# A change to a kernel

A Trainium2 kernel in raw Bass. Each change is traced through the code before it is run; then its result is given, and at the end why.

## The inputs

From the reference program:

~~~python
kernel_name = 'mk_conv_attn_hybrid_d2_conv_nchw384_r4_2e5aeb'
~~~

The reference program's inputs, by name, type and shape:

~~~text
x: float32 [32, 96, 32, 32]
L0_conv_qkv_w: float32 [96, 288]
L0_conv_proj_w: float32 [96, 96]
L0_conv_proj_b: float32 [96]
L0_conv_ln_g: float32 [96]
L0_conv_ln_b: float32 [96]
L0_conv_fc1_w: float32 [96, 384]
L0_conv_fc1_b: float32 [384]
L0_conv_fc2_w: float32 [384, 96]
L0_conv_fc2_b: float32 [96]
L1_attn_Wk: float32 [96, 96]
L1_attn_Wq: float32 [96, 96]
L1_attn_Wv: float32 [96, 96]
L1_attn_Wp: float32 [96, 96]
L1_attn_bp: float32 [96]
L1_ffn_W1: float32 [384, 96]
L1_ffn_b1: float32 [384]
L1_ffn_W2: float32 [96, 384]
L1_ffn_b2: float32 [96]
~~~

## The kernel

This version passes the check below. Parts that the changes do not touch are left out, as marked.

~~~python
import concourse.bass as bass
from concourse import mybir
from contextlib import ExitStack
import math
FP32 = mybir.dt.float32
BF16 = mybir.dt.bfloat16
U32 = mybir.dt.uint32
ALU = mybir.AluOpType
ACT = mybir.ActivationFunctionType
AX = mybir.AxisListType
BATCH, C, SIDE = 32, 96, 32
L = SIDE * SIDE
P = 128
TILES = L // P
BANK = 512
# ... lines 16 to 19 left out
HEADS, HD = 6, C // 6
ROWS = L * C // HD
NHEADS = BATCH * HEADS
PW = 3 * HD // 2
PACK = PW + HD + PW
STACK = 6 * HD
# ... lines 26 to 28 left out
NEG = -1.0e30
def _bcast(ap, axis, n):
    ap = ap.unsqueeze(axis)
    shape = list(ap.shape)
    shape[axis] = n
    return ap.broadcast_to(shape)
def _above(sem_wait, sem, value):
    if not isinstance(value, int) or value > 0:
        sem_wait(sem, value)
def _constants(nc, ctx):
    def sb(name, shape, dt=FP32):
        return ctx.enter_context(nc.sbuf_tensor(name, shape, dt))
    w = {}
    w["ident"] = sb("ident", [P, P])
    w["ident_bf"] = sb("ident_bf", [P, P], BF16)
    w["mask_queries"] = sb("mask_queries", [P, P], BF16)
# ... lines 45 to 62 left out
def prepare(nc, w, A):
    ctx = ExitStack()
    with ctx:
        def sb(name, shape, dt=FP32):
            return ctx.enter_context(nc.sbuf_tensor(name, shape, dt))
        def sem(name):
            return ctx.enter_context(nc.semaphore(name))
# ... lines 70 to 95 left out
        bank = [ctx.enter_context(nc.psum_tensor(f"prep{i}", [P, BANK], FP32)) for i in range(8)]
# ... lines 97 to 121 left out
        with nc.Block() as block:
# ... lines 123 to 129 left out
            def _(pool):
# ... lines 131 to 134 left out
                link(pool.affine_select(out=w["ident"][:, :], in_=w["ident"][:, :], compare_op=ALU.not_equal,
                                        fill=1.0, base=0, pattern=[[-1, P]], channel_multiplier=1), 2)
                link(pool.memset(w["ident_bf"][:, :], 0.0), 3)
                link(pool.affine_select(out=w["ident_bf"][:, :], in_=w["ident_bf"][:, :], compare_op=ALU.not_equal,
                                        fill=1.0, base=0, pattern=[[-1, P]], channel_multiplier=1), 4)
                link(pool.memset(w["mask_queries"][:, :], 0.0), 5)
                link(pool.affine_select(out=w["mask_queries"][:, :], in_=w["mask_queries"][:, :],
                                        compare_op=ALU.is_ge, fill=NEG, base=0, pattern=[[-1, P]],
                                        channel_multiplier=1), 6)
                n = 6
                for name, size, value in (("group_mean", GN_CH, 1.0 / GN_CH),
# ... lines 146 to 148 left out
                    link(pool.affine_select(out=v, in_=v, compare_op=ALU.is_ge, fill=0.0, base=0,
                                            pattern=[[-size, C // size], [0, size]], channel_multiplier=1), n + 2)
                    link(pool.affine_select(out=v, in_=v, compare_op=ALU.is_ge, fill=0.0, base=size - 1,
                                            pattern=[[size, C // size], [0, size]], channel_multiplier=-1), n + 3)
                    n += 3
                link(pool.memset(w["centre"][:, :], -1.0 / C), n + 1)
                link(pool.affine_select(out=w["centre"][:, :], in_=w["centre"][:, :], compare_op=ALU.not_equal,
                                        fill=1.0 - 1.0 / C, base=0, pattern=[[-1, C]], channel_multiplier=1), n + 2)
# ... lines 157 to 205 left out
            def _(pe):
# ... lines 207 to 218 left out
                for k in range(CHUNKS):
                    mm = pe.transpose(bank[7][:, k * C:(k + 1) * C], w2_raw[:, k * P:(k + 1) * P], idn[0:C, 0:C])
# ... lines 221 to 227 left out
def _pipeline(eng, body, items, stages, unroll, ahead=0):
    first = -(-(stages + 2) // unroll) * unroll
    count = (items - ahead - first) // unroll
    last = first + count * unroll
    def peeled(i):
        body(i, i % unroll, i // unroll, lambda s: 0 <= i - s < items)
    for i in range(-ahead, first):
        peeled(i)
    with eng.Fori(0, count) as k:
        for r in range(unroll):
            body(k * unroll + (first + r), r, k + first // unroll, lambda s: True)
    for i in range(last, items + stages - 1):
        peeled(i)
def _dmas(lap, slot, back, slots):
    return (lap + ((slot - back) // slots + 1)) * 16
def conv_block(nc, w, x_in, x1, rows):
    with ExitStack() as ctx:
        def sb(name, shape, dt=FP32):
            return ctx.enter_context(nc.sbuf_tensor("cb_" + name, shape, dt))
        def sem(name):
            return ctx.enter_context(nc.semaphore("cb_" + name))
        X = sb("x", [C, 2, L])
        XR = sb("x_again", [C, 2, L])
        X1 = sb("x1", [C, 2, L])
        XS = sb("xs", [C, 2, L])
# ... lines 253 to 256 left out
        QKV = sb("qkv", [P, 2, TILES, 4 * C])
# ... lines 258 to 264 left out
        KH = sb("k_hat", [P, 2, TILES, C])
        XN = sb("xn", [P, 2, TILES, C])
# ... lines 267 to 272 left out
        OH = sb("o_hat", [P, TILES, C])
        AM = sb("attn_matrix", [C, C])
        MM = sb("query_matrix", [C, C])
        XNT = sb("xn_t", [C, L])
        OHT = sb("o_hat_t", [C, L])
# ... lines 278 to 288 left out
        pq, pt, pf, po = (ctx.enter_context(nc.psum_tensor("cb_ps_" + n, [P, 2 * BANK], FP32))
                          for n in ("qkv", "turn", "hidden", "out"))
        KV, M_, G_ = po[0:C, 0:C], po[0:C, C:2 * C], po[0:C, 2 * C:2 * C + 3]
# ... lines 292 to 300 left out
        S = {n: sem(n) for n in names}
        def halves(ps):
            return ps[:, :].rearrange("p (a n) -> p a n", a=2)[:, :, 0:4 * C]
        with nc.Block() as block:
            @block.sync
            def _(sp):
                def body(i, r, lap, on):
# ... lines 308 to 326 left out
            def _(dve):
                def body(i, r, lap, on):
# ... lines 329 to 365 left out
                    if on(1):
                        dve.wait_ge(S["squares"], 2 * i)
                        dve.tensor_reduce(VS[:, :], SQ[:, :, 2 * C:3 * C], AX.X, ALU.add)
                        dve.tensor_reduce(NS[:, :, :],
                                          SQ[:, :, 0:2 * C].rearrange("p t (h d) -> p t h d", d=LIN_DIM),
                                          AX.X, ALU.add).then_inc(S["norm_sums"], 1)
# ... lines 372 to 375 left out
                        dve.tensor_tensor(XN[:, q, :, :], QKV[:, q, :, 3 * C:4 * C], _bcast(XRS[:, :], 2, C),
                                          ALU.mult).then_inc(S["xn_ready"], 1)
                        dve.tensor_tensor(KH[:, q, :, :].rearrange("p t (h d) -> p t h d", d=LIN_DIM),
                                          QKV[:, q, :, C:2 * C].rearrange("p t (h d) -> p t h d", d=LIN_DIM),
                                          _bcast(KR[:, :, :], 3, LIN_DIM), ALU.mult).then_inc(S["khat_ready"], 1)
                    if on(-1):
                        dve.wait_ge(x_loaded[q], _dmas(lap, r, -1, 2))
                        for a in range(2):
                            dve.bn_stats(STATS[:, a, :], X[:, q, a * BANK:(a + 1) * BANK]).then_inc(S["bn_parts"], 1)
                        dve.wait_ge(S["bn_parts"], 2 * i + 4)
                        _above(dve.wait_ge, S["g_done"], i + 1)
                    if on(3):
                        dve.wait_ge(S["out_done"], i - 2)
                        dve.wait_ge(xr_loaded[q], _dmas(lap, r, 3, 2))
                        _above(dve.wait_ge, x1_stored[q], _dmas(lap, r, 5, 2))
                        _above(dve.wait_ge, S["a_psum"], TILES * (i - 4))
                        dve.scalar_tensor_tensor(out=X1[:, q, :], in0=po[0:C, :], scalar=w["out_bias"][:, 0:1],
                                                 in1=XR[:, q, :], op0=ALU.add, op1=ALU.add).then_inc(S["x1_ready"], 1)
                    if on(-1):
                        dve.bn_aggr(MV[:, 0:2], STATS[:, :, :]).then_inc(S["bn_done"], 1)
                        dve.wait_ge(S["bn_done"], i + 2)
                        dve.scalar_tensor_tensor(out=MV[:, 2:3], in0=MV[:, 0:1], scalar=MV[:, 0:1], in1=MV[:, 1:2],
                                                 op0=ALU.mult, op1=ALU.add).then_inc(S["mv_ready"], 1)
                    if on(2):
                        dve.wait_ge(S["u_done"], i - 1)
                        dve.wait_ge(S["qv_ready"], i - 1)
                        _above(dve.wait_ge, S["ohat_ready"], i - 2)
# ... lines 403 to 406 left out
                    if on(0):
# ... lines 408 to 410 left out
                        _above(dve.wait_ge, S["u_done"], i - 1)
                        dve.tensor_scalar(XS[:, r, :], X[:, r, :], GS[:, 0:1], GV[:, 2:3], ALU.subtract,
                                          ALU.mult).then_inc(S["xs_ready"], 1)
                _pipeline(dve, body, BATCH, 7, 2, ahead=1)
            @block.gpsimd
            def _(pool):
                def body(i, r, lap, on):
                    q = (r + 1) % 2
                    if on(3):
                        pool.wait_ge(S["o_scale"], i - 2)
                        _above(pool.wait_ge, S["oht_psum"], i - 3)
                        pool.tensor_tensor(OH[:, :, :].rearrange("p t (h d) -> p (t h) d", d=LIN_DIM),
                                           O[:, :, :].rearrange("p t (h d) -> p (t h) d", d=LIN_DIM),
                                           _bcast(OI[:, :], 2, LIN_DIM), ALU.mult).then_inc(S["ohat_ready"], 1)
                    if on(5):
                        pool.wait_ge(S["a_scale"], i - 4)
                        _above(pool.wait_ge, rows_stored[q], _dmas(lap, r, 7, 2))
                        v = PK[:, q, :, PW:PW + HD].bitcast(FP32).rearrange("p (t j) d -> p t j d", j=HEADS)
                        pool.tensor_tensor(v, AQKV[:, q, :, 2 * C:3 * C].rearrange("p t (j d) -> p t j d", d=HD),
                                           _bcast(_bcast(ASC[:, q, :], 2, HEADS), 3, HD),
                                           ALU.mult).then_inc(S["v_ready"], 1)
                        pool.wait_ge(S["high_ready"], i - 4)
                        _above(pool.wait_ge, S["low_ready"], i - 5)
                        pool.tensor_tensor(AR1[:, :, :, :], AQK[:, :, :, :], part(q, 0),
                                           ALU.subtract).then_inc(S["rest_ready"], 1)
                    if on(1):
                        pool.wait_ge(S["norm_roots"], 2 * i)
                        pool.tensor_tensor(QV[:, q, :, :].rearrange("p t (h d) -> p t h d", d=LIN_DIM),
                                           QKV[:, q, :, 2 * C:3 * C].rearrange("p t (h d) -> p t h d", d=LIN_DIM),
                                           _bcast(NR[:, q, :, 0:8], 3, LIN_DIM), ALU.mult).then_inc(S["qv_ready"], 1)
                    if on(5):
                        pool.tensor_tensor(part(q, 1), AQK[:, :, :, :], part(q, 0),
                                           ALU.subtract).then_inc(S["mid_ready"], 1)
                _pipeline(pool, body, BATCH, 7, 2)
            @block.scalar
            def _(act):
                def body(i, r, lap, on):
# ... lines 448 to 451 left out
                    if on(2):
                        act.wait_ge(S["xnt_psum"], i - 1)
                        act.activation(XNT[:, :], pt[0:C, :], ACT.Copy).then_inc(S["xnt_ready"], 1)
# ... lines 455 to 461 left out
                    if on(1):
                        for t in range(TILES):
                            act.wait_ge(S["qkv_psum"], 8 * (i - 1) + t + 1)
                            act.activation(QKV[:, q, t, :], pq[:, (t % 2) * BANK:(t % 2) * BANK + 4 * C],
                                           ACT.Copy).then_inc(S["qkv_copied"], 1)
# ... lines 467 to 470 left out
                    if on(3):
                        act.wait_ge(S["oht_psum"], i - 2)
                        act.activation(OHT[:, :], pt[0:C, :], ACT.Copy).then_inc(S["oht_ready"], 1)
                    if on(5):
                        act.wait_ge(S["qk_ready"], i - 4)
                        _above(act.wait_ge, rows_stored[q], _dmas(lap, r, 7, 2))
                        act.activation(part(q, 0), AQK[:, :, :, :], ACT.Copy).then_inc(S["high_ready"], 1)
# ... lines 478 to 486 left out
                    if on(2):
                        for k in range(CHUNKS):
                            for a in range(2):
                                act.wait_ge(S["fc1_psum"], 6 * (i - 2) + 2 * k + a + 1)
                                act.activation(HT[:, r, k, a * BANK:(a + 1) * BANK], pf[:, a * BANK:(a + 1) * BANK],
                                               ACT.Silu, bias=w["fc1_bias"][:, k:k + 1]).then_inc(S["hid_ready"], 1)
                    if on(4):
                        for t in range(TILES):
                            act.wait_ge(S["a_psum"], TILES * (i - 4) + t + 1)
                            if t == 0:
                                _above(act.wait_ge, S["v_ready"], i - 5)
                                _above(act.wait_ge, S["a_sums"], i - 4)
                            act.activation(AQKV[:, r, t, :], pq[:, (t % 2) * BANK:(t % 2) * BANK + 3 * C], ACT.Copy)
                            act.activation(ASQ[:, t, :], pq[:, (t % 2) * BANK + 3 * C:(t % 2) * BANK + 4 * C],
                                           ACT.Square).then_inc(S["a_copied"], 1)
                _pipeline(act, body, BATCH, 7, 2)
            @block.tensor
            def _(pe):
                def hidden(i, k):
                    for a in range(2):
                        if k:
                            pe.wait_ge(S["hid_ready"], 6 * (i - 2) + 2 * k + a - 1)
                        pe.matmul(pf[:, a * BANK:(a + 1) * BANK], w["fc1"][:, k * P:(k + 1) * P],
                                  XNT[:, a * BANK:(a + 1) * BANK], start=True, stop=True).then_inc(S["fc1_psum"], 1)
                def body(i, r, lap, on):
                    q = (r + 1) % 2
                    if on(2):
                        pe.wait_ge(S["xn_ready"], i - 1)
                        _above(pe.wait_ge, S["oht_ready"], i - 3)
                        for t in range(TILES):
                            mm = pe.transpose(pt[0:C, t * P:(t + 1) * P], XN[:, r, t, :], w["ident"][:, :])
                        mm.then_inc(S["xnt_psum"], 1)
# ... lines 519 to 521 left out
                    if on(2):
                        for t in range(TILES):
                            mm = pe.matmul(KV, KH[:, r, t, :], QKV[:, r, t, 2 * C:3 * C], start=(t == 0),
                                           stop=(t == TILES - 1))
                        mm.then_inc(S["kv_done"], 1)
# ... lines 527 to 530 left out
                    if on(1):
                        pe.wait_ge(S["xs_ready"], i)
                        for t in range(TILES):
# ... lines 534 to 539 left out
                            pe.matmul(pq[:, (t % 2) * BANK:(t % 2) * BANK + 4 * C], XS[:, q, t * P:(t + 1) * P],
# ... lines 541 to 545 left out
                    if on(3):
# ... lines 547 to 549 left out
                        for t in range(TILES):
                            mm = pe.transpose(pt[0:C, t * P:(t + 1) * P], OH[:, t, :], w["ident"][:, :])
                        mm.then_inc(S["oht_psum"], 1)
                    if on(2):
                        pe.wait_ge(S["xnt_ready"], i - 1)
                        _above(pe.wait_ge, S["o_ready"], i - 2)
                        hidden(i, 0)
                    if on(3):
                        if on(2):
                            pe.wait_ge(S["m_ready"], i - 1)
                        for a in range(2):
                            half = slice(a * BANK, (a + 1) * BANK)
                            for k in range(CHUNKS):
                                pe.matmul(po[0:C, half], w["fc2"][:, k, :], HT[:, q, k, half], start=(k == 0),
                                          stop=False)
                            if a == 0:
                                pe.wait_ge(S["oht_ready"], i - 2)
                            mm = pe.matmul(po[0:C, half], w["proj"][:, :], OHT[:, half], start=False, stop=True)
                        mm.then_inc(S["out_done"], 1)
                    if on(2):
                        hidden(i, 1)
                        hidden(i, 2)
                    if on(4):
                        for t in range(TILES):
                            if t >= 2:
                                pe.wait_ge(S["a_copied"], 8 * (i - 4) + t - 1)
                            elif on(1):
                                pe.wait_ge(S["qkv_copied"], 8 * (i - 1) + t + 7)
                            elif on(5):
                                pe.wait_ge(S["a_copied"], 8 * (i - 5) + t + 7)
                            pe.matmul(pq[:, (t % 2) * BANK:(t % 2) * BANK + 4 * C], X1[:, r, t * P:(t + 1) * P],
                                      w["w_attn"][:, :], start=True, stop=True).then_inc(S["a_psum"], 1)
                    if on(2):
                        pe.wait_ge(S["m_ready"], i - 1)
                        pe.wait_ge(S["hid_ready"], 6 * (i - 1))
                        for t in range(TILES):
                            c0 = (t // 4) * BANK + (t % 4) * C
                            mm = pe.matmul(pf[:, c0:c0 + C], XS[:, r, t * P:(t + 1) * P], MM[:, :], start=True,
                                           stop=True)
                        mm.then_inc(S["u_done"], 1)
                _pipeline(pe, body, BATCH, 7, 2)
def _score_units():
    half = TILES // 2
    units = [[(kb, kb, 1) for kb in range(half)], [(kb, kb, 1) for kb in range(half, TILES)]]
    units += [[(kb, half, half)] for kb in range(half)]
    units += [[(kb, kb + 1, half - 1 - kb), (TILES - 2 - kb, TILES - 1 - kb, kb + 1)] for kb in range(half - 1)]
    return units
def _quarter(qb):
    half = TILES // 2
    return qb if qb < half else TILES - 1 - qb
def causal_attention(nc, w, rows, att):
# ... lines 601 to 620 stand in the diff
        def pb(name, shape, dt=FP32):
            return ctx.enter_context(nc.psum_tensor("at_ps_" + name, shape, dt))
        def sem(name):
            return ctx.enter_context(nc.semaphore("at_" + name))
        ST = sb("stacks", [P, SLOTS, TILES, PACK], U32)
        SPREAD = sb("spread", [P, SLOTS, 2, TILES, P], BF16)
        TURNED = sb("turned", [P, SLOTS, 2, TILES, P], BF16)
# ... lines 628 to 636 stand in the diff
        RC = sb("recip", [P, TILES])
# ... lines 638 to 655 stand in the diff
        with nc.Block() as block:
            @block.sync
            def _(sp):
                def body(i, r, lap, on):
                    if on(0):
                        _above(sp.wait_ge, S["spread"], i)
                        sp.dma_start(ST[:, r, :, :], src[i]).then_inc(loaded[r], 16)
                    if on(1):
                        q = (r - 1) % SLOTS
                        if not on(0):
                            sp.wait_ge(S["spread"], i)
# ... lines 667 to 679 stand in the diff
            def _(pool):
                pool.memset(V[:, :, :, HD:VW], 0.0).then_inc(S["zeros_set"], 1)
                pool.wait_ge(S["zeros_set"], 1)
                pool.memset(V[:, :, :, HD:HD + 1], 1.0)
                pool.memset(SPREAD[:, :, :, :, STACK:P], 0.0).then_inc(S["ends_set"], 1)
                pool.wait_ge(S["ends_set"], 1)
                pool.memset(SPREAD[:, :, 0, :, STACK:STACK + 2], 1.0)
# ... lines 687 to 692 stand in the diff
                        _above(pool.wait_ge, turned_in[r], _dmas(lap, r, SLOTS, SLOTS))
                        v = ST[:, r, :, PW:PW + HD].bitcast(FP32)
                        pool.tensor_tensor(V[:, r, :, 0:HD], v, ONE[:, :, :].broadcast_to([P, TILES, HD]), ALU.mult)
                        k, q = ST[:, r, :, 0:PW], ST[:, r, :, PW + HD:PACK]
                        ks, qs = (SPREAD[:, r, m, :, 0:STACK].bitcast(U32) for m in range(2))
                        h = HD // 2
                        pool.tensor_copy(ks[:, :, 0:3 * h], k)
                        pool.tensor_copy(ks[:, :, 3 * h:5 * h], k[:, :, 0:2 * h])
                        pool.tensor_copy(ks[:, :, 5 * h:6 * h], k[:, :, 0:h])
                        pool.tensor_copy(qs[:, :, 0:3 * h].rearrange("p t (m d) -> p t m d", m=3),
                                         q[:, :, 0:h].rearrange("p t (m d) -> p t m d", m=1)
                                         .broadcast_to([P, TILES, 3, h]))
                        pool.tensor_copy(qs[:, :, 3 * h:5 * h].rearrange("p t (m d) -> p t m d", m=2),
# ... lines 706 to 750 stand in the diff
                        mm = pe.matmul(pk[:, bank_k, c0:c0 + n * P], KT[:, slot, kb * P:(kb + 1) * P],
                                       QT[:, slot, q0 * P:(q0 + n) * P], start=(c0 == 0), stop=True,
                                       skip_group_check=True)
                        c0 += n * P
                    mm.then_inc(S["k_scores"], 1)
                def values(h, slot, v):
                    u = (v + DIAG) % NU
                    if u < DIAG:
                        pe.wait_ge(S["masked"], h + 1)
# ... lines 760 to 863 stand in the diff
    with ExitStack() as ctx:
        def sb(name, shape, dt=FP32):
            return ctx.enter_context(nc.sbuf_tensor("ff_" + name, shape, dt))
        def sem(name):
            return ctx.enter_context(nc.semaphore("ff_" + name))
        AR = sb("att_rows", [P, 2, TILES, C])
        X1 = sb("x1", [C, 2, L])
        AT = sb("att_t", [C, L])
        X2 = sb("x2", [C, GB, L])
        SQ = sb("squares", [P, TILES, C])
        VS = sb("var_sums", [P, TILES])
        VR = sb("var_roots", [P, TILES])
        SCALE = sb("scale", [P, TILES])
        XN = sb("xn", [P, 2, TILES, C])
        XNT = sb("xn_t", [C + 1, L])
        Y1 = sb("hidden", [P, GB, CHUNKS, L])
        Y2 = sb("ffn", [C, GB, L])
        OUT = sb("out", [C, 2, L])
        G1, G2 = sb("max1", [P, GB * CHUNKS]), sb("max2", [C, GB])
        ROW = sb("row_of_ones", [1, P])
        M1, M2 = sb("group_max1", [P, 4]), sb("group_max2", [C, 4])
        pt, py, pc, pf = (ctx.enter_context(nc.psum_tensor("ff_ps_" + n, [P, 2 * BANK], FP32))
                          for n in ("turn", "out", "centred", "hidden"))
        xc = pc[:, :].rearrange("p (a n) -> p a n", a=2)[:, :, 0:4 * C]
        a_loaded = [sem(f"att_loaded{i}") for i in range(2)]
        x_loaded = [sem(f"x1_loaded{i}") for i in range(2)]
        stored = [sem(f"stored{i}") for i in range(2)]
        names = ("ones_set att_turned att_copied y_done x2_ready xc_done squares var_sums var_roots scale xn_ready "
                 "xn_turned xnt_ready y1_psum y1_copied y1_max max1 all_max1 scale1 gelu h_ready y2_psum y2_ready "
                 "y2_max max2 all_max2 scale2 limited out_ready").split()
        S = {n: sem(n) for n in names}
        def groups(eng, body):
            body(0, lambda j: j, GB)
            with eng.Fori(1, GROUPS) as g:
                body(g, lambda j: g * GB + j, GB)
            body(GROUPS, lambda j: GROUPS * GB + j, REST)
        def first(g):
            return isinstance(g, int) and g == 0
        with nc.Block() as block:
            @block.sync
            def _(sp):
                def load(j, entry):
                    sp.dma_start(AR[:, j % 2, :, :], att[entry].rearrange("(t p) c -> p t c", p=P)
                                 ).then_inc(a_loaded[j % 2], 16)
                    sp.dma_start(X1[:, j % 2, :], x1[entry]).then_inc(x_loaded[j % 2], 16)
                def body(g, n, size):
                    for j in range(GB):
                        if not first(g):
                            sp.wait_ge(S["out_ready"], n(j + 1) - GB)
                            sp.dma_start(y_out[n(j) - GB], OUT[:, j % 2, :]).then_inc(stored[j % 2], 16)
                        if size == GB:
                            sp.wait_ge(S["att_turned"], n(j + 1))
                            sp.wait_ge(S["x2_ready"], n(j + 1))
                            load(j, n(j + 2))
                    if size == REST:
                        for j in range(REST):
                            sp.wait_ge(S["x2_ready"], n(j + 1))
                            sp.dma_start(y_out[n(j)], X2[:, j, :]).then_inc(stored[j % 2], 16)
                load(0, 0)
                load(1, 1)
                groups(sp, body)
                for r in range(2):
                    sp.wait_ge(stored[r], 16 * (BATCH // 2))
            @block.tensor
            def _(pe):
                pe.wait_ge(S["ones_set"], 2)
                def body(g, n, size):
                    full = size == GB
                    def hidden(j, k):
                        for a in range(2):
                            if k or j:
                                pe.wait_ge(S["y1_copied"], 6 * n(j) + 2 * k + a - 1)
                            pe.matmul(pf[:, a * BANK:(a + 1) * BANK], w["w1"][:, k * P:(k + 1) * P],
                                      XNT[:, a * BANK:(a + 1) * BANK], start=True, stop=True
# ... lines 938 to 943 left out
                    def spread_max(M, name, all_name, g):
                        parts = M.shape[0]
                        pe.wait_ge(S[name], 2 * g + 2)
                        pe.matmul(pc[0:parts, BANK:BANK + 1], ROW[:, 0:parts], M[0:1, 1:2], start=True, stop=True
                                  ).then_inc(S[all_name], 1)
                    for j in range(size + 2):
                        if full and j >= 2:
                            pe.wait_ge(S["xn_ready"], n(j - 1))
                            for t in range(TILES):
                                mm = pe.transpose(pt[0:C, t * P:(t + 1) * P], XN[:, j % 2, t, :], w["ident"][:, :])
                            mm.then_inc(S["xn_turned"], 1)
                        if full and 1 <= j <= size:
                            pe.wait_ge(S["x2_ready"], n(j))
                            for t in range(TILES):
                                c0 = (t // 4) * BANK + (t % 4) * C
                                mm = pe.matmul(pc[:, c0:c0 + C], X2[:, j - 1, t * P:(t + 1) * P], w["centre"][:, :],
                                               start=True, stop=True)
                            mm.then_inc(S["xc_done"], 1)
                        if j < size:
# ... lines 963 to 965 left out
                            for t in range(TILES):
                                mm = pe.transpose(pt[0:C, t * P:(t + 1) * P], AR[:, j % 2, t, :], w["ident"][:, :])
                            mm.then_inc(S["att_turned"], 1)
# ... lines 969 to 973 left out
                        if j < size:
# ... lines 975 to 979 left out
                            for a in range(2):
                                half = slice(a * BANK, (a + 1) * BANK)
                                mm = pe.matmul(py[0:C, half], w["wp"][:, :], AT[:, half], start=True, stop=True)
                            mm.then_inc(S["y_done"], 1)
# ... lines 984 to 992 left out
                    for j in range(size):
# ... lines 994 to 996 left out
                        for k in range(CHUNKS):
                            pe.wait_ge(S["h_ready"], 3 * n(j) + k + 1)
                            for a in range(2):
                                half = slice(a * BANK, (a + 1) * BANK)
                                mm = pe.matmul(banks[0:C, half], w["w2"][:, k, :], Y1[:, j, k, half], start=(k == 0),
                                               stop=(k == CHUNKS - 1))
                        mm.then_inc(S["y2_psum"], 1)
                groups(pe, body)
            @block.scalar
            def _(act):
                def body(g, n, size):
                    full = size == GB
                    for j in range(size + 2):
                        if full and j >= 2:
                            act.wait_ge(S["xn_turned"], n(j - 1))
                            act.activation(XNT[0:C, :], pt[0:C, :], ACT.Copy).then_inc(S["xnt_ready"], 1)
                        if j < size:
                            act.wait_ge(S["att_turned"], n(j + 1))
                            act.activation(AT[:, :], pt[0:C, :], ACT.Copy).then_inc(S["att_copied"], 1)
# ... lines 1016 to 1022 left out
                        if full and j >= 2:
                            for k in range(CHUNKS):
                                for a in range(2):
                                    act.wait_ge(S["y1_psum"], 6 * n(j - 2) + 2 * k + a + 1)
                                    act.activation(Y1[:, j - 2, k, a * BANK:(a + 1) * BANK],
                                                   pf[:, a * BANK:(a + 1) * BANK], ACT.Copy
# ... lines 1029 to 1042 left out
            def _(dve):
                dve.memset(ROW[:, :], 1.0).then_inc(S["ones_set"], 1)
                dve.memset(XNT[C:C + 1, :], 1.0).then_inc(S["ones_set"], 1)
                def group_scale(g, entry, peak, maxima, M, name, all_name, scale_name):
                    dve.wait_ge(S[peak], entry)
                    dve.tensor_reduce(M[:, 0:1], maxima[:, :], AX.X, ALU.max).then_inc(S[name], 1)
                    dve.wait_ge(S[all_name], 2 * g + 1)
                    dve.tensor_reduce(M[0:1, 1:2], pc[0:1, 0:M.shape[0]], AX.X, ALU.max).then_inc(S[name], 1)
# ... lines 1051 to 1055 left out
                def body(g, n, size):
# ... lines 1057 to 1062 left out
                    def output(j):
# ... lines 1064 to 1066 left out
                        if j >= 2:
                            dve.wait_ge(stored[j % 2], (g * (GB // 2) + (j // 2 - GB // 2)) * 16)
                        dve.scalar_tensor_tensor(out=OUT[:, j % 2, :], in0=Y2[:, j, :], scalar=-LIMIT,
                                                 in1=X2[:, j, :], op0=ALU.max, op1=ALU.add
                                                 ).then_inc(S["out_ready"], 1)
# ... lines 1072 to 1074 left out
                    for j in range(max(size + 2, GB)):
                        if not first(g) and j < GB:
                            output(j)
                        if full and 1 <= j <= size:
                            q = (j - 1) % 2
                            dve.wait_ge(S["squares"], n(j))
                            dve.tensor_reduce(VS[:, :], SQ[:, :, :], AX.X, ALU.add).then_inc(S["var_sums"], 1)
# ... lines 1082 to 1089 left out
                        if j < size:
                            dve.wait_ge(S["y_done"], n(j + 1))
                            if not first(g):
                                dve.wait_ge(S["out_ready"], n(j + 1) - GB)
# ... lines 1094 to 1147 left out
~~~

## The check

Each version is built for the chip and then run in the instruction-level simulator with its race detector on. The run must end, and the outputs must be finite and agree with the reference within bounds. A version can fail by a data race, a semaphore race, a deadlock, NaN or inf, wrong values, a read of memory that it has not written, or a refusal by the build. The simulator fills memory that was never written with NaN and refuses most reads of bytes that still belong to an earlier tile.

## Change 1, to the kernel above

~~~diff
--- before.py
+++ after.py
@@ -601,20 +601,23 @@
     scale = C ** -0.5
     UNITS = _score_units()
     NU = len(UNITS)
-    QUNITS = [(qb, k0, min(BANK, (qb + 1) * P - k0)) for qb in range(TILES)
-              for k0 in range(0, (qb + 1) * P, BANK)]
-    NQ = len(QUNITS)
-    SLOTS = 4
     DIAG = 2
+    HALF = TILES // 2
     RING = NU - DIAG
+    SLOTS = 6
     BATCH_UNITS = 3
-    QBANKS, KBANKS = 3, 2
-    LAG = 4
-    VALUES_LAG = LAG + 2
-    MAX_TURN, OUT_TURN = 3, 8
+    KBANKS = 2
+    QBANKS = 4
+    QROWS = [(7, 0), (6, 2), (5, 0), (4, 2), (3, 0), (2, 1), (1, 2), (0, 3)]
+    QFREE = [-2, 0, 1, 2, 3, 3, 4, 4]
+    NQ = len(QROWS)
+    QSTEP = [0, 1, 2, 3, 5, 6, 7, 8]
+    LAG = 8
+    VALUES_LAG = LAG + 4
+    MAX_TURN, MAX_COPY, MAX_SEND = 3, 3, 4
+    OUT_COPY, OUT_TURN = 3, 6
+    OUT_QROW = 6
     VW = 32
-    OUT_QUNIT = -(-NQ * (OUT_TURN + 1) // NU) - 1
-    HALF = TILES // 2
     with ExitStack() as ctx:
         def sb(name, shape, dt=FP32):
             return ctx.enter_context(nc.sbuf_tensor("at_" + name, shape, dt))
@@ -628,9 +631,9 @@
         V = sb("v", [P, SLOTS, TILES, VW])
         KT = TURNED[:, :, 0, :, :].rearrange("p s t n -> p s (t n)")
         QT = TURNED[:, :, 1, :, :].rearrange("p s t n -> p s (t n)")
-        MX = sb("unit_max", [P, 2, TILES, 2])
-        NM = sb("neg_max", [P, TILES])
-        MP = sb("max_parts", [P, TILES, 32], BF16)
+        NM = sb("neg_max", [P, 2, TILES])
+        MP = sb("max_parts", [P, 2, P], BF16)
+        MT = sb("max_rows", [2 * TILES, 2, P], BF16)
         PR = sb("probs", [P, RING, BANK])
         DP = sb("diag_probs", [P, 2, DIAG, BANK])
         TICK = sb("tick", [P, 2])
@@ -638,18 +641,18 @@
         ONE = sb("one", [P, 1, 1])
         OT = sb("out_t", [P, 2 * P])
         AT = sb("att", [P, SLOTS, TILES, HD])
-        pq = pb("queries", [P, QBANKS, BANK])
+        pq = pb("queries", [P, QBANKS * BANK])
         pk = pb("keys", [P, KBANKS, BANK])
-        pv = pb("values", [P, 2, BANK])
+        pv = pb("values", [P, 2 * P])
         bank = pb("turn", [P, BANK])
-        turned = bank[:, :].bitcast(BF16)
-        out_t = [pv[:, i, 0:2 * P] for i in range(2)]
+        max_ps = bank[:, 2 * P:2 * P + P // 2].bitcast(BF16)
         out_ps = bank[:, 0:2 * P].rearrange("p (t d) -> p t d", d=VW)
         loaded = [sem(f"loaded{i}") for i in range(SLOTS)]
         stored = [sem(f"stored{i}") for i in range(SLOTS)]
         turned_in = [sem(f"turned_in{i}") for i in range(SLOTS)]
-        names = ("zeros_set one_set ends_set masked max_set parts_set spread q_scores unit_max head_max "
-                 "max_high max_parts max_turned max_ready k_scores probs values out_copied out_turned recip out_ready").split()
+        max_in = [sem(f"max_in{i}") for i in range(SLOTS)]
+        names = ("zeros_set one_set ends_set parts_set masked spread q_scores row_max max_high max_parts max_turned "
+                 "max_copied k_scores probs values out_copied out_turned recip out_ready").split()
         S = {n: sem(n) for n in names}
         src = rows.rearrange("b l (j n) -> (b l j) n", n=PACK).rearrange("(h t p) n -> h p t n", t=TILES, p=P)
         dst = att.rearrange("b l (j d) -> (b l j) d", d=HD).rearrange("(h t p) d -> h p t d", t=TILES, p=P)
@@ -667,13 +670,13 @@
                         sp.dma_start_transpose(TURNED[:, q, :, :, :].rearrange("p m t n -> p (m t) n"),
                                                SPREAD[:, q, :, :, :].rearrange("p m t n -> p (m t n)")
                                                ).then_inc(turned_in[q], 16)
-                    if on(5):
-                        q = (r - 5) % SLOTS
-                        sp.wait_ge(S["out_ready"], i - 4)
-                        sp.dma_start(dst[i - 5][:, 0:HALF, :], AT[:, q, 0:HALF, :]).then_inc(stored[q], 16)
-                        sp.dma_start(dst[i - 5][:, HALF:TILES, :], AT[:, q, TILES - 1:HALF - 1:-1, :]
+                    if on(6):
+                        q = (r - 6) % SLOTS
+                        sp.wait_ge(S["out_ready"], i - 5)
+                        sp.dma_start(dst[i - 6][:, 0:HALF, :], AT[:, q, 0:HALF, :]).then_inc(stored[q], 16)
+                        sp.dma_start(dst[i - 6][:, HALF:TILES, :], AT[:, q, TILES - 1:HALF - 1:-1, :]
                                      ).then_inc(stored[q], 16)
-                _pipeline(sp, body, NHEADS, 6, SLOTS)
+                _pipeline(sp, body, NHEADS, 7, SLOTS)
                 for r in range(SLOTS):
                     sp.wait_ge(stored[r], 2 * 16 * (NHEADS // SLOTS))
             @block.gpsimd
@@ -687,6 +690,14 @@
                 pool.memset(ONE[:, :, :], 1.0).then_inc(S["one_set"], 1)
                 pool.wait_ge(S["one_set"], 1)
                 def body(i, r, lap, on):
+                    if on(4):
+                        slot = (r - 4) % SLOTS
+                        pool.wait_ge(S["probs"], NU * (i - 4) + DIAG)
+                        pool.tensor_tensor(TICK[:, slot % 2:slot % 2 + 1], ONE[:, :, 0], ONE[:, :, 0], ALU.mult)
+                        blocks = DP[:, slot % 2, :, :].rearrange("p u (t n) -> p (u t) n", n=P)
+                        pool.affine_select(out=blocks, in_=blocks, compare_op=ALU.is_ge, fill=0.0, base=0,
+                                           pattern=[[0, TILES], [1, P]], channel_multiplier=-1
+                                           ).then_inc(S["masked"], 1)
                     if on(0):
                         pool.wait_ge(loaded[r], _dmas(lap, r, 0, SLOTS))
                         _above(pool.wait_ge, S["values"], NU * (i - SLOTS + 1))
@@ -706,45 +717,36 @@
                                          q[:, :, h:2 * h].rearrange("p t (m d) -> p t m d", m=1)
                                          .broadcast_to([P, TILES, 2, h]))
                         pool.tensor_copy(qs[:, :, 5 * h:6 * h], q[:, :, 2 * h:3 * h]).then_inc(S["spread"], 1)
-                    if on(3):
-                        slot = (r - 3) % SLOTS
-                        pool.wait_ge(S["probs"], NU * (i - 3) + DIAG)
-                        pool.tensor_tensor(TICK[:, slot % 2:slot % 2 + 1], ONE[:, :, 0], ONE[:, :, 0], ALU.mult)
-                        blocks = DP[:, slot % 2, :, :].rearrange("p u (t n) -> p (u t) n", n=P)
-                        pool.affine_select(out=blocks, in_=blocks, compare_op=ALU.is_ge, fill=0.0, base=0,
-                                           pattern=[[0, TILES], [1, P]], channel_multiplier=-1
-                                           ).then_inc(S["masked"], 1)
-                _pipeline(pool, body, NHEADS, 5, SLOTS)
+                _pipeline(pool, body, NHEADS, 7, SLOTS)
             @block.tensor
             def _(pe):
-                def turn_max(h, bank_read):
+                def turn_max(h, slot):
                     pe.wait_ge(S["max_parts"], h + 1)
-                    bank_read()
-                    for t in range(TILES):
-                        mm = pe.transpose(turned[96:128, t * P:(t + 1) * P], MP[:, t, :], w["ident_bf"][:, :])
-                    mm.then_inc(S["max_turned"], 1)
-                def turn_out(h, bank_read):
+                    _above(pe.wait_ge, S["out_ready"], h - 2)
+                    pe.transpose(max_ps[:, :], MP[:, slot % 2, :], w["ident_bf"][:, :]
+                                 ).then_inc(S["max_turned"], 1)
+                def turn_out(h):
                     pe.wait_ge(S["out_copied"], h + 1)
-                    bank_read()
+                    pe.wait_ge(S["max_copied"], min(h + 3, NHEADS) if isinstance(h, int) else h + 3)
                     for a in range(2):
                         mm = pe.transpose(bank[:, a * P:(a + 1) * P], OT[:, a * P:(a + 1) * P], w["ident"][:, :])
                     mm.then_inc(S["out_turned"], 1)
                 def query_scores(h, r, lap, u):
                     slot = (r - 2) % SLOTS
-                    qb, k0, n = QUNITS[u]
+                    qb, b0 = QROWS[u]
                     if u == 0:
                         pe.wait_ge(turned_in[slot], _dmas(lap, r, 2, SLOTS))
-                    _above(pe.wait_ge, S["unit_max"], NQ * h + u - QBANKS + 1)
-                    diag = k0 + n == (qb + 1) * P
-                    mm = pe.matmul(pq[:, u % QBANKS, 0:n], QT[0:STACK, slot, qb * P:(qb + 1) * P],
-                                   KT[0:STACK, slot, k0:k0 + n], start=True, stop=True)
-                    if diag:
-                        mm = pe.matmul(pq[:, u % QBANKS, n - P:n], w["ident_bf"][:, :], w["mask_queries"][:, :],
-                                       start=False, stop=True, skip_group_check=True)
-                    mm.then_inc(S["q_scores"], 1)
-                def key_scores(h, slot, u):
+                    _above(pe.wait_ge, S["row_max"], NQ * h + QFREE[u])
+                    n = (qb + 1) * P
+                    for k0 in range(0, n, BANK):
+                        m = min(BANK, n - k0)
+                        pe.matmul(pq[:, b0 * BANK + k0:b0 * BANK + k0 + m], QT[0:STACK, slot, qb * P:n],
+                                  KT[0:STACK, slot, k0:k0 + m], start=True, stop=True)
+                    pe.matmul(pq[:, b0 * BANK + n - P:b0 * BANK + n], w["ident_bf"][:, :], w["mask_queries"][:, :],
+                              start=False, stop=True, skip_group_check=True).then_inc(S["q_scores"], 1)
+                def key_scores(h, slot, lands, u):
                     if u == 0:
-                        pe.wait_ge(S["max_ready"], h + 1)
+                        pe.wait_ge(max_in[slot], lands)
                     _above(pe.wait_ge, S["probs"], NU * h + u - KBANKS + 1)
                     bank_k, c0 = (slot * NU + u) % KBANKS, 0
                     for kb, q0, n in UNITS[u]:
@@ -760,104 +762,91 @@
                     else:
                         pe.wait_ge(S["probs"], NU * h + u + 1)
                     if v == 0:
-                        _above(pe.wait_ge, S["out_copied"], h - 1)
+                        _above(pe.wait_ge, S["out_copied"], h)
                     probs = DP[:, slot % 2, u, :] if u < DIAG else PR[:, u - DIAG, :]
                     c0 = 0
                     for kb, q0, n in UNITS[u]:
                         for qb in range(q0, q0 + n):
                             row, col = VW * _quarter(qb), P * (qb // HALF)
-                            mm = pe.matmul(out_t[slot % 2][row:row + VW, col:col + P], V[:, slot, kb, :],
+                            mm = pe.matmul(pv[row:row + VW, col:col + P], V[:, slot, kb, :],
                                            probs[:, c0:c0 + P],
                                            start=(v == 0), stop=True, skip_group_check=True)
                             c0 += P
                     mm.then_inc(S["values"], 1)
                 def body(i, r, lap, on):
-                    def out_read():
-                        _above(pe.wait_ge, S["out_ready"], i - 4)
-                    def max_read():
-                        if on(3):
-                            pe.wait_ge(S["max_ready"], i - 2)
-                        else:
-                            out_read()
-                    nq = 0
                     for u in range(NU):
                         if u == MAX_TURN and on(3):
-                            turn_max(i - 3, out_read)
+                            turn_max(i - 3, (r - 3) % SLOTS)
                         if on(2):
-                            want = -(-NQ * (u + 1) // NU)
-                            while nq < want:
-                                query_scores(i - 2, r, lap, nq)
-                                nq += 1
-                        back = 3 if u >= LAG else 4
+                            for nq in range(NQ):
+                                if QSTEP[nq] == u:
+                                    query_scores(i - 2, r, lap, nq)
+                        back, k = 3 - (u - LAG) // NU, (u - LAG) % NU
                         if on(back):
-                            key_scores(i - back, (r - back) % SLOTS, (u - LAG) % NU)
-                        back = 3 if u >= VALUES_LAG else 4
-                        v = (u - VALUES_LAG) % NU
+                            key_scores(i - back, (r - back) % SLOTS, _dmas(lap, r, back, SLOTS), k)
+                        back, v = 3 - (u - VALUES_LAG) // NU, (u - VALUES_LAG) % NU
                         if on(back) and v % BATCH_UNITS == BATCH_UNITS - 1:
-                            for w in range(v - BATCH_UNITS + 1, v + 1):
-                                values(i - back, (r - back) % SLOTS, w)
-                        if u == OUT_TURN and on(4):
-                            turn_out(i - 4, max_read)
-                _pipeline(pe, body, NHEADS, 5, SLOTS)
+                            for x in range(v - BATCH_UNITS + 1, v + 1):
+                                values(i - back, (r - back) % SLOTS, x)
+                        if u == OUT_TURN and on(5):
+                            turn_out(i - 5)
+                _pipeline(pe, body, NHEADS, 7, SLOTS)
             @block.scalar
             def _(act):
                 def body(i, r, lap, on):
                     for u in range(NU):
-                        back = 3 if u >= LAG else 4
+                        back, k = 3 - (u - LAG) // NU, (u - LAG) % NU
                         if on(back):
-                            v = (u - LAG) % NU
-                            act.wait_ge(S["k_scores"], NU * (i - back) + v + 1)
-                            slot = (r - back) % SLOTS
-                            if v < DIAG:
-                                if v == 0:
-                                    _above(act.wait_ge, S["values"], NU * (i - back - 1))
-                                probs = DP[:, slot % 2, v, :]
+                            h, slot = i - back, (r - back) % SLOTS
+                            act.wait_ge(S["k_scores"], NU * h + k + 1)
+                            if k < DIAG:
+                                if k == 0:
+                                    _above(act.wait_ge, S["values"], NU * (h - 1))
+                                probs = DP[:, slot % 2, k, :]
                             else:
-                                _above(act.wait_ge, S["values"], NU * (i - back - 1) + v - DIAG + 1)
-                                probs = PR[:, v - DIAG, :]
-                            act.activation(probs, pk[:, (slot * NU + v) % KBANKS, :], ACT.Exp,
+                                _above(act.wait_ge, S["values"], NU * (h - 1) + k - DIAG + 1)
+                                probs = PR[:, k - DIAG, :]
+                            act.activation(probs, pk[:, (slot * NU + k) % KBANKS, :], ACT.Exp,
                                            scale=scale).then_inc(S["probs"], 1)
-                        if u == OUT_TURN - 2 and on(4):
-                            act.wait_ge(S["values"], NU * (i - 3))
-                            act.activation(OT[:, :], out_t[r % 2], ACT.Copy).then_inc(S["out_copied"], 1)
-                _pipeline(act, body, NHEADS, 5, SLOTS)
+                        if u == MAX_COPY and on(3):
+                            act.wait_ge(S["max_turned"], i - 2)
+                            _above(act.wait_ge, max_in[(r - 5) % SLOTS], _dmas(lap, r, 5, SLOTS))
+                            act.activation(MT[:, (r - 3) % 2, :], max_ps[0:2 * TILES, :], ACT.Copy
+                                           ).then_inc(S["max_copied"], 1)
+                        if u == MAX_SEND and on(3):
+                            q = (r - 3) % SLOTS
+                            act.wait_ge(S["max_copied"], i - 2)
+                            act.dma_start(QT[STACK:STACK + 2, q, :], MT[:, q % 2, :]).then_inc(max_in[q], 16)
+                        if u == OUT_COPY and on(5):
+                            act.wait_ge(S["values"], NU * (i - 4))
+                            act.activation(OT[:, :], pv[:, :], ACT.Copy).then_inc(S["out_copied"], 1)
+                _pipeline(act, body, NHEADS, 7, SLOTS)
             @block.vector
             def _(dve):
-                dve.memset(MX[:, :, :, :], -3.0e38).then_inc(S["max_set"], 1)
                 dve.memset(MP[:, :, :], 0.0).then_inc(S["parts_set"], 1)
-                dve.wait_ge(S["max_set"], 1)
                 dve.wait_ge(S["parts_set"], 1)
                 def body(i, r, lap, on):
-                    for u, (qb, k0, n) in enumerate(QUNITS):
+                    for u, (qb, b0) in enumerate(QROWS):
                         if on(2):
                             dve.wait_ge(S["q_scores"], NQ * (i - 2) + u + 1)
-                            dve.tensor_reduce(MX[:, r % 2, qb, k0 // BANK:k0 // BANK + 1], pq[:, u % QBANKS, 0:n], AX.X,
-                                              ALU.max).then_inc(S["unit_max"], 1)
-                        if u == 0 and on(3):
-                            dve.wait_ge(S["head_max"], i - 2)
-                            _above(dve.wait_ge, S["max_turned"], i - 3)
-                            dve.tensor_copy(MP[:, :, 0], NM[:, :]).then_inc(S["max_high"], 1)
-                        if u == 1 and on(3):
-                            dve.wait_ge(S["max_high"], i - 2)
-                            dve.tensor_tensor(MP[:, :, 1], NM[:, :], MP[:, :, 0],
-                                              ALU.subtract).then_inc(S["max_parts"], 1)
-                        if u == 3 and on(3):
-                            dve.wait_ge(S["max_turned"], i - 2)
-                            dve.tensor_copy(QT[96:128, (r - 3) % SLOTS, :], turned[96:128, :]
-                                            ).then_inc(S["max_ready"], 1)
-                        if u == OUT_QUNIT and on(4):
-                            dve.wait_ge(S["out_turned"], i - 3)
+                            dve.tensor_reduce(NM[:, r % 2, qb:qb + 1], pq[:, b0 * BANK:b0 * BANK + (qb + 1) * P], AX.X,
+                                              ALU.max, negate=True).then_inc(S["row_max"], 1)
+                        if u == OUT_QROW and on(5):
+                            q = (r - 5) % SLOTS
+                            dve.wait_ge(S["out_turned"], i - 4)
                             dve.reciprocal(RC[:, :], out_ps[:, :, HD]).then_inc(S["recip"], 1)
-                            dve.wait_ge(S["recip"], i - 3)
-                            _above(dve.wait_ge, stored[r], 2 * _dmas(lap, r, 8, SLOTS))
-                            dve.tensor_tensor(AT[:, r, :, :], out_ps[:, :, 0:HD], _bcast(RC[:, :], 2, HD),
+                            dve.wait_ge(S["recip"], i - 4)
+                            _above(dve.wait_ge, stored[q], 2 * _dmas(lap, r, 5 + SLOTS, SLOTS))
+                            dve.tensor_tensor(AT[:, q, :, :], out_ps[:, :, 0:HD], _bcast(RC[:, :], 2, HD),
                                               ALU.mult).then_inc(S["out_ready"], 1)
                     if on(2):
-                        dve.wait_ge(S["unit_max"], NQ * (i - 1))
-                        _above(dve.wait_ge, S["max_parts"], i - 2)
-                        dve.tensor_reduce(NM[:, :], MX[:, r % 2, :, :], AX.X, ALU.max,
-                                          negate=True).then_inc(S["head_max"], 1)
-                _pipeline(dve, body, NHEADS, 5, SLOTS)
+                        dve.wait_ge(S["row_max"], NQ * (i - 1))
+                        _above(dve.wait_ge, S["max_turned"], i - 3)
+                        dve.tensor_copy(MP[:, r % 2, 0:TILES], NM[:, r % 2, :]).then_inc(S["max_high"], 1)
+                        dve.wait_ge(S["max_high"], i - 1)
+                        dve.tensor_tensor(MP[:, r % 2, TILES:2 * TILES], NM[:, r % 2, :], MP[:, r % 2, 0:TILES],
+                                          ALU.subtract).then_inc(S["max_parts"], 1)
+                _pipeline(dve, body, NHEADS, 7, SLOTS)
 def project_and_ffn(nc, w, att, x1, y_out):
     LIMIT = QB - QEPS
     REST = BATCH - GROUPS * GB
~~~

### Trace

1. Hunks in order.
- Constants: `SLOTS` 4 to 6, `LAG` 8, `VALUES_LAG` 12, query rows `QROWS`/`QFREE`/`QSTEP` replace `QUNITS`.
- Buffers: `NM` and `MP` doubled, `MT` new, `MX` gone.
- PSUM and semaphores: `pq` four banks, `pv` 1 KiB, `max_ps` and `out_ps` share `bank`; new `max_in`, `row_max`, `max_copied`.
- sync: store at stage 6.
- gpsimd: masking moved ahead of the spread, stage 4.
- tensor: new `turn_max`, `turn_out`, row-wise queries, one `pv`.
- scalar: copies `max_ps`, sends `MT` by DMA.
- vector: one reduce per row, output at stage 5, `MP` at the end.

2. Loop numbers. TILES = 8, HALF = 4, so NU = 2 + 4 + 3 = 9 and RING = 7. NHEADS = 192. With 7 stages and unroll 6, `first` = 12, count = 30 and `last` = 192. The peeled tail is i = 192 to 197, and r = i % 6 throughout. The added SBUF is small (two more slots at about 12 KiB each). Named PSUM is 4 + 2 + 0.5 + 1 banks. Whether a 1 KiB tensor is padded to a bank is not printed, so no verdict rests on it.

3. Are the `pq` banks reused safely? Rows use banks (0,1), (2,3), (0,1), (2,3), 0, 1, 2, 3. Row 0 waits `row_max` 8h-2, so the last head's rows 4 and 5 have been read. Row 1 waits 8h, covering rows 6 and 7. Rows 2 and 3 wait 1 and 2, rows 4 and 5 wait 3, and rows 6 and 7 wait 4. Each is exactly the last reader of its banks. The mask matmul lies in the bank of the last piece: for n = 640 and b0 = 2 it covers columns 512 to 640 of that span, in bank 3, which the second matmul started. Sound.

4. Are `NM` and `MP` safe? `MP[:, r % 2, ...]` for head i-2 waits `max_turned` i-3, which covers head i-4 of the same parity. `NM` parity is rewritten after `q_scores` of iteration i. PE issued those scores after `turn_max(i-4)`, which waited `max_parts` i-3, so the reads of `NM` are ordered. High and low parts are separated by `max_high` i-1.

5. Does the new DMA carry the right values? The transpose puts `MP` columns 0 to 15 on rows 0 to 15. `MT` is [16, 128], and the destination `QT[STACK:STACK + 2, q, :]` is [2, 1024]. In row-major order, rows 0 to 7 become row 96 and rows 8 to 15 become row 97, which is the high and low maximum. Rows 98 to 127 hold the zeros of `SPREAD`. Both sides have 2048 elements of bf16 with different shapes. The Trainium skill does not say whether the builder wants equal shapes, so some doubt stays there.

6. Is that DMA ordered? ACT waits `max_copied` i-2 before sending. `MT` reuse waits `max_in[(r - 5) % SLOTS]`: at i = 5 the value is 16 for head 0, and at i = 6 it is 16 for head 1, slot 1. `key_scores` unit 0 waits `max_in[slot]` for its own head. The crossbar write of the same slot came before `query_scores` through `turned_in`. Later slot reuse waits through `spread` on the values of head h-6. The DMA engines page says of transposes that one next to ordinary DMAs needs nothing.

7. Can the lags deadlock? For head h, key unit 0 is at iteration h+3, u = 8, and units 1 to 8 at h+4, u = 0 to 7. Values run at (h+4, u=5), (h+4, u=8) and (h+5, u=2). ACT copies `pv` at (h+5, u=3). The next head's values 0 at (h+5, u=5) wait `out_copied` h+1, which is satisfiable. `turn_max` at u = 3 waits for the previous DVE iteration, whose own `out_turned` comes from PE u = 6 of that iteration. Pool's mask of head i-4 needs units 0 and 1, at PE (i-1, u=8) and (i, u=0), neither of which needs spread i. No cycle.

8. Is `OT` overwritten early? ACT writes it after `values` 9(i-4), issued by PE at (i, u=2), later than `turn_out(i-6)` at (i-1, u=6). PE matmuls complete in program order, so this closes.

9. Who protects `bank[:, 0:2 * P]` from `turn_out` while DVE reads the previous head? DVE reads `out_ps` twice, in the reciprocal and in the multiply, then increments `out_ready`. `turn_out(h)` waits only `out_copied` h+1 and `max_copied` min(h+3, NHEADS). The only PE wait on `out_ready` is in `turn_max`: `_above(pe.wait_ge, S["out_ready"], h - 2)`. At a middle trip, i = 100, `turn_max(97)` waits 95, so head 94 has been read before `turn_out(95)` at u = 6. Good there.

10. The tail. `turn_max` runs under `on(3)`, so its last call is i = 194, head 191, waiting `out_ready` 189 (heads 0 to 188). `turn_out(189)` at i = 194 is therefore covered. At i = 195, i-3 = 192, so there is no `turn_max`, yet `on(5)` holds and `turn_out(190)` runs. It waits `out_copied` 191 and `max_copied` 192. It needs head 189 read, which is `out_ready` 190.

11. Could another chain supply that order? DVE reads head 189 in its iteration 194.
- At i = 195 PE waits `probs`, `masked`, `out_copied` and `max_copied`.
- `probs` and both copies come from ACT, which waits on `k_scores`, `values`, `max_turned`, `max_copied` and `max_in`. The last DVE increment these lead back to is `max_parts` of head 191, made in DVE iteration 193.
- `masked` comes from Pool, which waits on `probs` there.
- The store on sync waits `out_ready` 190, but nothing on PE waits for the store.

No path leads from DVE iteration 194 to PE's `turn_out(190)`. The removed `max_read` had an else branch calling `out_read()`, which waited `out_ready` i-4 when `on(3)` was false; the new code has no counterpart. At i = 196, `turn_out(191)` is likewise unordered with the reads of head 190.

12. Remaining places. The early side: `turn_max(1)` at i = 4 follows key unit 0 of head 0, which waited `max_in[0]`, so `max_ps` had been read. The output store waits `out_ready` i-5 for head i-6, and `AT` reuse waits both DMAs of head i-11 (32 at i = 11). Both hold.

13. Weighing. The structure holds in steady state, and the finding lies in the drain: PE writes the same PSUM bytes that DVE reads, with no semaphore between them, for heads 190 and 191. The absence of an order is certain on every schedule, though a friendly timing would keep the values right. The DMA's unequal shapes and the half-bank `pv` are lesser doubts resting on the builder. The expected first failure is a data race on `bank`.

Verdict before the run: it fails with a data race (chance of passing: 12 in 100).

### Result

The version failed with a data race.

~~~text
PsumBankConflict: PSUM bank conflict (core 0): PE WRITE(at_ps_turn) and the earlier DVE READ(at_ps_turn) both use PSUM bank 7, partitions 0-31, and nothing orders them: the earlier instruction is DVE instruction #3124 and engine PE is only synchronized with DVE instructions through #3122.
Prior Instruction I-7886 : DVE TensorTensor wait:S[at_stored3]>=992 out=[dt.float32@at_att_set+384:[[768, 128], [1, 128]]] in=[dt.float32@at_ps_turn_set:[[512, 128], [32, 8], [1, 16]], dt.float32@at_recip_set:[[8, 128], [1, 8], [0, 16]]] op=AluOpType.mult  update:S[at_out_ready]++1
Current Instruction I-6485 :  PE Matmult wait:S[at_max_copied]>=192 out=[dt.float32@at_ps_turn_set:[[512, 128], [1, 128]]] in=[dt.float32@ident_set:[[128, 128], [1, 128]], dt.float32@at_out_t_set:[[256, 128], [1, 128]]] start_tensor_calc=True stop_tensor_calc=True is_transpose=True tile_size=(128, 128) tile_position=(0, 0) 
~~~

## Trying a fix

Steps 10 and 11 found it. DVE #3124, waiting `stored3` 992, is head 189's multiply; the PE transpose waiting `max_copied` 192 belongs to `turn_out(190)`. Both use bank 7, and PE is synchronized only through #3122. `turn_out` itself has to wait `out_ready` h, which also covers head 191.

~~~diff
--- before.py
+++ after.py
@@ -728,4 +728,5 @@
                 def turn_out(h):
                     pe.wait_ge(S["out_copied"], h + 1)
+                    _above(pe.wait_ge, S["out_ready"], h)
                     pe.wait_ge(S["max_copied"], min(h + 3, NHEADS) if isinstance(h, int) else h + 3)
                     for a in range(2):
~~~

Count h of `out_ready` comes after both DVE reads of head h-1, so heads 190 and 191 are ordered too. In the loop `turn_max(h + 2)` already waited for that same count, so nothing new can block there. In the tail DVE needs only `out_turned` from the previous PE iteration and stores that precede it, so no cycle appears. What remains is a value or store fault that the race hid. Chance of passing: 90 in 100.

The patched version passed the check.

The run confirms that the wait on `out_ready` h clears the reported conflict and that none of the faults the check looks for shows behind it; the patched version was not run on a chip. It cures the fault for heads 190 and 191 and gives up no part of the change. The forecast's "DVE needs only `out_turned`" and stores leaves out DVE's wait on its own `recip`, which adds no cycle.

## Why change 1 failed

The Trainium skill's PSUM page gives the rule: a TensorE write and a VectorE read of one bank and quadrant must be kept apart by a semaphore. On a chip an overlap raises `PSUM_COLLISION` and spoils the read; whether the timing would produce one was not run. Before the change, `max_read` waited on `max_ready` in the trips with `on(3)` and fell back on `out_read()` in the others.

The trace in hindsight. Steps 9 to 11 decided it, by the real cause, and the failure that step 13 expected is the one that came. The message names one of the two drain cases of step 11; the write for head 191 against the read of head 190 rests on the code, and the same wait covers it.

The patched version keeps the [16, 128] to [2, 1024] DMA of step 5 and the 1 KiB `pv` of step 2, so the builder accepts both.

To carry over. When a pipeline's stages are moved and a wait guarding a shared PSUM bank sits in a block with its own `on(...)` condition, run the peeled tail: check each use of the bank in the trips where that block no longer runs.
